# A change to a kernel

A Trainium2 kernel in Tile for eight cores. Each change is traced through the code before it is run; then its result is given, and at the end why.

## The inputs

From the reference program:

~~~python
kernel_name = 'mk_sandwich_d1_jaxref_r8_7c907a'
~~~

The reference program's inputs, by name, type and shape, before any split over the cores:

~~~text
L0_attn_x: bfloat16 [16, 512, 128]
L0_attn_w_qkv: bfloat16 [384, 128]
L0_attn_b_qkv: bfloat16 [384]
L0_attn_w_lepe: bfloat16 [128, 1, 3]
L0_attn_b_lepe: bfloat16 [128]
L0_ffn_gate_w: bfloat16 [8, 128]
L0_ffn_gate_b: bfloat16 [8]
L0_ffn_w1: bfloat16 [8, 256, 128]
L0_ffn_b1: bfloat16 [8, 256]
L0_ffn_w3: bfloat16 [8, 256, 128]
L0_ffn_b3: bfloat16 [8, 256]
L0_ffn_w2: bfloat16 [8, 128, 128]
L0_ffn_b2: bfloat16 [8, 128]
L0_ffn_sw1: bfloat16 [256, 128]
L0_ffn_sb1: bfloat16 [256]
L0_ffn_sw3: bfloat16 [256, 128]
L0_ffn_sb3: bfloat16 [256]
L0_ffn_sw2: bfloat16 [128, 128]
L0_ffn_sb2: bfloat16 [128]
~~~

## The kernel

This version passes the check below. Lines that stand in the diff are not repeated here, as marked.

~~~python
import contextlib
import numpy as np
import ml_dtypes
# ... lines 4 to 12 stand in the diff
    P = 128
    ident = np.eye(P, dtype=np.float32)
    swap = np.zeros((P, P), np.float32)
    for c in range(P):
        swap[c, c ^ 1] = 1.0
    c = np.arange(P)
    m = (c % 8) // 2
    freq = np.exp((2 * m).astype(np.float32) * np.float32(-np.log(10000.0) / 8))
    col = np.arange(512)
    tok = 2 * (col % 256) + col // 256
    ang = tok.astype(np.float32)[None, :] * freq[:, None].astype(np.float32)
    cos = np.cos(ang)
    sin = np.sin(ang) * np.where(c % 2 == 0, -1.0, 1.0)[:, None]
    mask = np.stack([((c % 64) // 8 == i).astype(np.float32) for i in range(8)], 1)
    cws = np.zeros((P, 8, 128), np.float32)
    for e in range(8):
# ... lines 29 to 35 stand in the diff
        o += v.shape[1]
    return np.concatenate(list(parts.values()), 1).astype(ml_dtypes.bfloat16), off
def kernel(tc, ins, outs):
    nc = tc.nc
    V, S, G, T = nc.vector, nc.scalar, nc.gpsimd, nc.tensor
    out = outs[0]
    x = ins["L0_attn_x"]
    cdata, coff = _consts()
    cdram = nc.inline_tensor(cdata, name="kconsts")
    es = contextlib.ExitStack()
    cp = es.enter_context(tc.sbuf_pool(name="cp", bufs=1))
    wp = es.enter_context(tc.sbuf_pool(name="wp", bufs=2))
    pS = es.enter_context(tc.psum_pool(name="pS", bufs=2))
    pU = es.enter_context(tc.psum_pool(name="pU", bufs=1))
    pM = es.enter_context(tc.psum_pool(name="pM", bufs=3))
    def bc(ap, n):
        return ap.unsqueeze(len(ap.shape)).broadcast_to(list(ap.shape) + [n])
    xt = cp.tile([128, 2, 2, 2, 128], BF, name="xt")
    xv = x[:, :, :].rearrange("b (h p t) c -> b h p t c", h=2, t=2)
    K = cp.tile([128, cdata.shape[1]], BF, name="K")
    n1, n2 = coff["cos"][0], coff["cws"][0]
    wq = cp.tile([128, 3, 128], BF, name="wq")
    bq = cp.tile([128, 3], BF, name="bq")
    wl = cp.tile([128, 3], BF, name="wl")
    bl = cp.tile([1, 128], BF, name="bl")
# ... lines 61 to 67 stand in the diff
    nc.sync.dma_start(out=bl[:], in_=ins["L0_attn_b_lepe"][:].rearrange("(o c) -> o c", o=1))
    for h in range(2):
        nc.sync.dma_start(out=xt[:, 1, h], in_=xv[1, h])
    wn = cp.tile([128, 9, 2, 2, 128], BF, name="wn")
    bn = cp.tile([128, 9, 2, 2], BF, name="bn")
    for k, nm in enumerate(("w1", "w3")):
        nc.sync.dma_start(out=wn[:, 0:8, k, :, :],
                          in_=ins["L0_ffn_" + nm][:, :, :].rearrange("e (f s) d -> f e s d", s=2))
        nc.sync.dma_start(out=wn[:, 8, k, :, :],
                          in_=ins["L0_ffn_s" + nm][:, :].rearrange("(f s) d -> f s d", s=2))
    for k, nm in enumerate(("b1", "b3")):
        nc.sync.dma_start(out=bn[:, 0:8, k, :], in_=ins["L0_ffn_" + nm][:, :].rearrange("e (f s) -> f e s", s=2))
        nc.sync.dma_start(out=bn[:, 8, k, :], in_=ins["L0_ffn_s" + nm][:].rearrange("(f s) -> f s", s=2))
    w2n = cp.tile([128, 9, 128], BF, name="w2n")
    nc.sync.dma_start(out=w2n[:, 0:8, :], in_=ins["L0_ffn_w2"][:, :, :].rearrange("e d f -> d e f"))
    nc.sync.dma_start(out=w2n[:, 8, :], in_=ins["L0_ffn_sw2"][:, :])
    nc.sync.dma_start(out=K[:, n2:], in_=cdram[:, n2:])
    gwn = cp.tile([8, 128], BF, name="gwn")
    nc.sync.dma_start(out=gwn[:], in_=ins["L0_ffn_gate_w"][:, :])
    gb = cp.tile([128, 8], BF, name="gb")
    nc.sync.dma_start(out=gb[:], in_=ins["L0_ffn_gate_b"][:].partition_broadcast(128))
    b2a = cp.tile([9, 128], BF, name="b2a")
    nc.sync.dma_start(out=b2a[0:8, :], in_=ins["L0_ffn_b2"][:, :])
    nc.sync.dma_start(out=b2a[8:9, :], in_=ins["L0_ffn_sb2"][:].rearrange("(o f) -> o f", o=1))
    def C(k, lo=0, hi=None):
        o, n = coff[k]
        return K[:, o + lo:o + (n if hi is None else hi)]
    epsc = cp.tile([128, 1], F32, name="epsc")
# ... lines 96 to 101 stand in the diff
    V.memset(xn[:, :, :, :, 127:128], 1.0)
    xnT = cp.tile([128, 2, 2, 258], BF, name="xnT")
    V.memset(xnT[:, :, :, 0:1], 0.0)
    V.memset(xnT[:, :, :, 257:258], 0.0)
    Va = cp.tile([128, 2, 4, 16, 9], BF, name="Va")
    V.memset(Va[:, :, :, :, 8:9], 1.0)
    xTs = [cp.tile([128, 2, 128], BF, name="xTs%d" % i) for i in range(2)]
    for i in range(2):
        V.memset(xTs[i][96:128], 1.0)
    def rstd_pool(st, n):
        r = wp.tile([128, n], F32, name="rp%d" % n)
        G.tensor_scalar(out=r[:], in0=st[:, :, 1], scalar1=1e-5, scalar2=1.0, op0=OP.add, op1=OP.mult)
        G.tensor_tensor(out=r[:], in0=r[:], in1=mh[:, :n], op=OP.pow)
        return r
    def rstd_act(st, n):
        r = wp.tile([128, n], F32, name="ra%d" % n)
        S.activation(r[:], st[:, :, 1], A.Sqrt, bias=epsc[:])
        V.reciprocal(out=r[:], in_=r[:])
        return r
    WQ = cp.tile([128, 6, 128], BF, name="WQ")
    wqp = cp.tile([128, 3, 128], BF, name="wqp")
# ... lines 123 to 128 stand in the diff
        G.tensor_copy(out=wqp[:, 2, 127:128], in_=bq[:, 2:3])
        p = pM.tile([128, 3, 128], BF, name="pmt", tag="pm")
# ... lines 131 to 137 stand in the diff
            G.tensor_scalar(out=dg[:, t, :], in0=C("ident"), scalar1=w3[:, t:t + 1], scalar2=1.0, op0=OP.mult,
                            op1=OP.mult)
        p = pM.tile([128, 3, 128], F32, name="pm", tag="pm")
        for t in range(3):
            T.matmul(p[:, t, :], lhsT=wqp[:, 2, :], rhs=dg[:, t, :], start=True, stop=(t != 1))
            if t == 1:
                T.matmul(p[:, t, :], lhsT=C("e127")[0:1, :], rhs=bl[:], start=False, stop=True)
        V.tensor_copy(out=WQ[:, 3:6, :], in_=p[:])
# ... lines 146 to 159 stand in the diff
        yield
        p = pM.tile([128, 2, 128], BF, name="pmt", tag="pm")
        for t in range(2):
            T.transpose(out=p[:, t, :], in_=xn[:, b, h, t, :], identity=C("ident"))
        V.tensor_copy(out=xnT[:, b, :, 1 + 128 * h:129 + 128 * h], in_=p[:])
        yield
        rhs = xnT[:, b, :, 1 + 128 * h:129 + 128 * h]
        cs, sn = (C(k).rearrange("p (t q) -> p t q", t=2)[:, :, sl] for k in ("cos", "sin"))
        f = {}
        for s in (1, 0):
            p = pM.tile([128, 2, 128], F32, name="pm", tag="pm")
# ... lines 171 to 234 stand in the diff
    gT = cp.tile([128, 8], BF, name="gT")
    wnp = cp.tile([128, 9, 4, 128], BF, name="wnp")
    def ffn_weights():
        for e in range(9):
            w = wn[:, e].rearrange("p k s d -> p (k s) d")
            G.tensor_tensor(out=wnp[:, e, :, 0:127], in0=w[:, :, 0:127], in1=bc(w[:, :, 127], 127), op=OP.subtract)
            G.tensor_copy(out=wnp[:, e, :, 127], in_=bn[:, e].rearrange("p k s -> p (k s)"))
            p = pM.tile([128, 4, 128], BF, name="pmt", tag="pm")
            for q in range(4):
                T.transpose(out=p[:, q, :], in_=wnp[:, e, q, :], identity=C("ident"))
            V.tensor_copy(out=WF[:, e], in_=p[:])
            yield
        for lo, hi in ((0, 5), (5, 9)):
            p = pM.tile([128, 5, 128], BF, name="pmt", tag="pm")
            for e in range(lo, hi):
                T.transpose(out=p[:, e - lo, :], in_=w2n[:, e, :], identity=C("ident"))
            V.tensor_copy(out=W2[:, lo:hi, :], in_=p[:, :hi - lo, :])
            yield
        p = pM.tile([128, 8], BF, name="pmt", tag="pm")
        T.transpose(out=p[:], in_=gwn[:], identity=C("ident")[0:8, 0:8])
# ... lines 255 to 406 stand in the diff
            if not da:
                da = next(a, "end") == "end"
# ... lines 409 to 422 stand in the diff
~~~

## The check

Each version is built for the chip and then run in the instruction-level simulator with its race detector on. The run must end, and the outputs must be finite and agree with the reference within bounds. A version can fail by a data race, a semaphore race, a deadlock, NaN or inf, wrong values, a read of memory that it has not written, or a refusal by the build. The simulator fills memory that was never written with NaN and refuses most reads of bytes that still belong to an earlier tile. Tile gives a tile its slot at its first write; tiles of one tag take their slots in the order in which the code first writes them, while other ready work may be reordered; a deadlock over slots is found when the kernel is built.

## Change 1, to the kernel above

~~~diff
--- before.py
+++ after.py
@@ -4,9 +4,12 @@
 from concourse import mybir
 BF = mybir.dt.bfloat16
 F32 = mybir.dt.float32
+I32 = mybir.dt.int32
 A = mybir.ActivationFunctionType
 OP = mybir.AluOpType
 AX = mybir.AxisListType
+SCALE = float(1.0 / np.sqrt(8.0))
+SAFE_BOUND = 64.0 / SCALE
 def input_shard_spec():
     return {"L0_attn_x": (("core_a", "core_b", "hbm"), None, None)}
 def _consts():
@@ -29,7 +32,8 @@
         cws[e, e, :] = 1.0
     e127 = np.zeros((P, 128), np.float32)
     e127[0, 127] = 1.0
-    parts = dict(ident=ident, swap=swap, mask=mask, e127=e127, cos=cos, sin=sin, cws=cws.reshape(P, 1024))
+    hblk = (c[:, None] // 8 == c[None, :] // 8).astype(np.float32)
+    parts = dict(ident=ident, swap=swap, mask=mask, e127=e127, hblk=hblk, cos=cos, sin=sin, cws=cws.reshape(P, 1024))
     off, o = {}, 0
     for k, v in parts.items():
         off[k] = (o, v.shape[1])
@@ -61,7 +65,7 @@
     nc.sync.dma_start(out=xt[:, 0, 0], in_=xv[0, 0])
     nc.scalar.dma_start(out=wq[:], in_=ins["L0_attn_w_qkv"][:, :].rearrange("(s p) c -> p s c", p=128))
     nc.sync.dma_start(out=xt[:, 0, 1], in_=xv[0, 1])
-    nc.gpsimd.dma_start(out=bq[:], in_=ins["L0_attn_b_qkv"][:].rearrange("(s p) -> p s", p=128))
+    nc.scalar.dma_start(out=bq[:], in_=ins["L0_attn_b_qkv"][:].rearrange("(s p) -> p s", p=128))
     nc.sync.dma_start(out=K[:, :n1], in_=cdram[:, :n1])
     nc.sync.dma_start(out=K[:, n1:n2], in_=cdram[:, n1:n2])
     nc.sync.dma_start(out=wl[:], in_=ins["L0_attn_w_lepe"][:, :, :].rearrange("c o k -> c (o k)"))
@@ -96,6 +100,12 @@
     neg1 = cp.tile([128, 1], F32, name="neg1")
     V.memset(epsc[:], 1e-5)
     V.memset(neg1[:], -1.0)
+    ones = cp.tile([128, 256], BF, name="ones")
+    V.memset(ones[:], 1.0)
+    UP, PO = {}, {}
+    chunks = [(0, 0, (0, 1)), (0, 1, (0, 1)), (1, 0, (0, 1)), (1, 1, (0, 1))]
+    NACT = (0, 2, 4, 6, 8)
+    WARM = 20
     mh = cp.tile([128, 8], F32, name="mh")
     V.memset(mh[:], -0.5)
     xn = cp.tile([128, 2, 2, 2, 128], BF, name="xn")
@@ -123,6 +133,9 @@
     msk = cp.tile([128, 8], F32, name="msk")
     w3 = cp.tile([128, 6], F32, name="w3")
     dg = cp.tile([128, 3, 128], BF, name="dg")
+    safe = cp.tile([128, 1], F32, name="safe")
+    unsafe = cp.tile([1, 1], I32, name="unsafe")
+    a1s = cp.tile([128, 4, 2, 128], BF, name="a1s")
     def attn_weights():
         G.tensor_tensor(out=wqp[:, :, 0:127], in0=wq[:, :, 0:127], in1=bc(wq[:, :, 127], 127), op=OP.subtract)
         G.tensor_scalar(out=wqp[:, 0:2, 127], in0=bq[:, 0:2], scalar1=1.0, scalar2=1.0, op0=OP.add, op1=OP.mult)
@@ -131,7 +144,27 @@
         for s in range(3):
             T.transpose(out=p[:, s, :], in_=wqp[:, s, :], identity=C("ident"))
         S.activation(WQ[:, 0:3, :], p[:], A.Copy)
-        G.tensor_copy(out=msk[:], in_=C("mask"))
+    def bound_scores():
+        ssq = cp.tile([128, 2], F32, name="ssq")
+        junk = cp.tile([128, 128], BF, name="junk")
+        for s in range(2):
+            S.activation(junk[:], wq[:, s, :], A.Square, accum_out=ssq[:, s:s + 1])
+        bsq = cp.tile([128, 2], F32, name="bsq")
+        G.tensor_tensor(out=bsq[:], in0=bq[:, 0:2], in1=bq[:, 0:2], op=OP.mult)
+        ssb = cp.tile([128, 2], BF, name="ssb")
+        G.tensor_tensor(out=ssb[:], in0=bsq[:], in1=ssq[:], op=OP.add)
+        p = pM.tile([128, 2], F32, name="pm", tag="pm")
+        T.matmul(p[:], lhsT=C("hblk"), rhs=ssb[:], start=True, stop=True)
+        S.activation(ssq[:], p[:], A.Sqrt, scale=130.5)
+        G.tensor_scalar(out=ssq[:], in0=ssq[:], scalar1=2.85, scalar2=1.0, op0=OP.add, op1=OP.mult)
+        G.tensor_tensor(out=ssq[:, 0:1], in0=ssq[:, 0:1], in1=ssq[:, 1:2], op=OP.mult)
+        bad = cp.tile([128, 1], BF, name="bad")
+        G.tensor_scalar(out=bad[:], in0=ssq[:, 0:1], scalar1=SAFE_BOUND, scalar2=1.0, op0=OP.is_gt, op1=OP.mult)
+        p = pM.tile([128, 1], F32, name="pm", tag="pm")
+        T.matmul(p[:], lhsT=ones[:, 0:128], rhs=bad[:], start=True, stop=True)
+        V.tensor_scalar(out=safe[:], in0=p[:], scalar1=0.5, scalar2=None, op0=OP.is_lt)
+        V.tensor_scalar(out=unsafe[:], in0=p[0:1, :], scalar1=0.5, scalar2=None, op0=OP.is_gt)
+        G.tensor_scalar(out=msk[:], in0=C("mask"), scalar1=safe[:, 0:1], scalar2=1.0, op0=OP.mult, op1=OP.mult)
     def lepe_weights():
         G.tensor_copy(out=w3[:, 0:3], in_=wl[:])
         for t in range(3):
@@ -146,14 +179,14 @@
         yield
     Qr = cp.tile([128, 2, 2, 256], BF, name="Qr")
     Km = cp.tile([128, 2, 8, 2, 256], BF, name="Km")
-    def front(b, h, use_act):
+    def front(b, h, mode, Qd=None, Kd=None, Vd=None):
         sl = slice(128 * h, 128 * h + 128)
         st6 = wp.tile([128, 2, 6], F32, name="st6")
         st = wp.tile([128, 2, 2], F32, name="st")
         for t in range(2):
             V.bn_stats(out=st6[:, t, :], in_=xt[:, b, h, t, :])
             V.bn_aggr(out=st[:, t, :], in_=st6[:, t, :])
-        r = rstd_act(st, 2) if use_act else rstd_pool(st, 2)
+        r = rstd_act(st, 2) if mode == "first" else rstd_pool(st, 2)
         for t in range(2):
             V.tensor_scalar(out=xn[:, b, h, t, 0:127], in0=xt[:, b, h, t, 0:127], scalar1=st[:, t, 0:1],
                             scalar2=r[:, t:t + 1], op0=OP.subtract, op1=OP.mult)
@@ -171,64 +204,116 @@
             T.matmul(p[:], lhsT=WQ[:, s, :], rhs=rhs, start=True, stop=True)
             ex = wp.tile([128, 2, 128], BF, name="ex")
             S.activation(ex[:], p[:], A.Exp, bias=neg1[:])
-            f[s] = wp.tile([128, 2, 128], BF, name="f")
+            f[s] = wp.tile([128, 2, 128], BF, name="f%d" % s)
             V.scalar_tensor_tensor(out=f[s][:], in0=ex[:], scalar=1.0, in1=p[:], op0=OP.min, op1=OP.max)
-        yield
+            yield
         for s in (1, 0):
             p2 = pM.tile([128, 2, 128], F32, name="pm", tag="pm")
             T.matmul(p2[:], lhsT=C("swap"), rhs=f[s][:], start=True, stop=True)
-            f1 = wp.tile([128, 2, 128], BF, name="f1")
+            f1 = wp.tile([128, 2, 128], BF, name="f1", bufs=4)
             V.tensor_tensor(out=f1[:], in0=f[s][:], in1=cs, op=OP.mult)
-            f2 = wp.tile([128, 2, 128], BF, name="f2")
+            f2 = wp.tile([128, 2, 128], BF, name="f2", bufs=4)
             V.tensor_tensor(out=f2[:], in0=p2[:], in1=sn, op=OP.mult)
-            if s == 1:
+            if s == 0:
+                V.tensor_tensor(out=Qr[:, b, :, sl] if Qd is None else Qd[:, b, :, sl], in0=f1[:], in1=f2[:],
+                                op=OP.add)
+            elif Kd is not None:
+                V.tensor_tensor(out=Kd[:, b, :, sl], in0=f1[:], in1=f2[:], op=OP.add)
+            else:
                 kr = wp.tile([128, 2, 128], BF, name="kr")
                 V.tensor_tensor(out=kr[:], in0=f1[:], in1=f2[:], op=OP.add)
                 for i in range(8):
-                    if i < 2:
-                        V.tensor_scalar(out=Km[:, b, i, :, sl], in0=kr[:], scalar1=msk[:, i:i + 1], scalar2=None,
-                                        op0=OP.mult)
+                    o = Km[:, b, i, :, sl]
+                    if i < 4:
+                        V.tensor_scalar(out=o, in0=kr[:], scalar1=msk[:, i:i + 1], scalar2=None, op0=OP.mult)
+                    elif mode == "first" and i >= 6:
+                        S.activation(o, kr[:], A.Copy, scale=msk[:, i:i + 1])
                     else:
-                        G.tensor_scalar(out=Km[:, b, i, :, sl], in0=kr[:], scalar1=msk[:, i:i + 1], scalar2=1.0,
-                                        op0=OP.mult, op1=OP.mult)
-            else:
-                V.tensor_tensor(out=Qr[:, b, :, sl], in0=f1[:], in1=f2[:], op=OP.add)
+                        G.tensor_scalar(out=o, in0=kr[:], scalar1=msk[:, i:i + 1], scalar2=1.0, op0=OP.mult,
+                                        op1=OP.mult)
             yield
         p = pM.tile([128, 2, 128], F32, name="pm", tag="pm")
         for t in range(2):
             T.matmul(p[:, t, :], lhsT=xnT[:, b, t, 1 + 128 * h:129 + 128 * h], rhs=WQ[:, 2, :], start=True, stop=True)
-        V.tensor_copy(out=Va[:, b, 2 * h:2 * h + 2, :, 0:8], in_=p[:].rearrange("p t (n d) -> p t n d", d=8))
-        yield
-    UP = {}
-    def attention(b, h):
+        pv = p[:].rearrange("p t (n d) -> p t n d", d=8)
+        if Vd is None:
+            V.tensor_scalar(out=Va[:, b, 2 * h:2 * h + 2, :, 0:8], in0=pv, scalar1=safe[:, 0:1], scalar2=None,
+                            op0=OP.mult)
+        else:
+            V.tensor_copy(out=Vd[:, b, 2 * h:2 * h + 2, :, :], in_=pv)
+        yield
+    def guarded_attention():
+        Q2 = cp.tile([128, 2, 2, 256], BF, name="Q2")
+        K2 = cp.tile([128, 2, 2, 256], BF, name="K2")
+        V2 = cp.tile([128, 2, 4, 16, 8], BF, name="V2")
+        for b in range(2):
+            for h in range(2):
+                drain(front(b, h, "slow", Q2, K2, V2))
+        mk = wp.tile([128, 8], F32, name="mk", bufs=1)
+        V.tensor_copy(out=mk[:], in_=C("mask"))
+        for b in range(2):
+            for i in range(8):
+                km = wp.tile([128, 2, 256], BF, name="km")
+                V.tensor_scalar(out=km[:], in0=K2[:, b], scalar1=mk[:, i:i + 1], scalar2=None, op0=OP.mult)
+                for tt in range(2):
+                    rows = slice(64 * tt, 64 * tt + 64)
+                    hd = 8 * tt + i
+                    for ch in range(4):
+                        h, t = ch // 2, ch % 2
+                        s = pM.tile([128, 512], F32, name="pm", tag="pm")
+                        T.matmul(s[:], lhsT=Q2[rows, b, t, 128 * h:128 * h + 128],
+                                 rhs=km[rows].rearrange("p t q -> p (t q)"), start=True, stop=True,
+                                 tile_position=(64 * tt, 0))
+                        nm = wp.tile([128, 2], F32, name="nm")
+                        V.tensor_reduce(out=nm[:, 0:1], in_=s[:], axis=AX.X, op=OP.max)
+                        V.tensor_scalar(out=nm[:, 0:1], in0=nm[:, 0:1], scalar1=-SCALE, scalar2=None, op0=OP.mult)
+                        e = wp.tile([128, 512], BF, name="es")
+                        S.activation(e[:], s[:], A.Exp, scale=SCALE, bias=nm[:, 0:1], accum_out=nm[:, 1:2])
+                        V.reciprocal(out=nm[:, 1:2], in_=nm[:, 1:2])
+                        pt = pM.tile([128, 4, 128], BF, name="pmt", tag="pm")
+                        for j in range(4):
+                            T.transpose(out=pt[:, j, :], in_=e[:, 128 * j:128 * j + 128], identity=C("ident"))
+                        eT = wp.tile([128, 4, 128], BF, name="eT")
+                        V.tensor_copy(out=eT[:], in_=pt[:])
+                        u = pM.tile([128, 8], F32, name="pm", tag="pm")
+                        for j in range(4):
+                            T.matmul(u[:], lhsT=eT[:, j, :], rhs=V2[:, b, 2 * (j % 2) + j // 2, hd, :],
+                                     start=(j == 0), stop=(j == 3))
+                        V.tensor_scalar(out=a1s[:, 2 * b + h, t, 8 * hd:8 * hd + 8], in0=u[:], scalar1=nm[:, 1:2],
+                                        scalar2=None, op0=OP.mult)
+    def attention(cid):
+        b, h, ts = chunks[cid]
+        nt = len(ts)
+        gn = 4 // nt
         sl = slice(128 * h, 128 * h + 128)
         U = pU.tile([128, 2, 16, 9], F32, name="U")
-        for ii in range(4):
+        n, total = 0, 16 * nt * 4
+        for ii in range(8 // gn):
             for kt in range(4):
                 kh, ktt = kt // 2, kt % 2
-                s = pS.tile([128, 2, 2, 2, 128], F32, name="s")
-                for gp in range(2):
+                s = pS.tile([128, 2, gn, nt, 128], F32, name="s")
+                for g in range(gn):
                     for tt in range(2):
                         rows = slice(64 * tt, 64 * tt + 64)
-                        T.matmul(s[:, tt, gp], lhsT=Km[rows, b, 2 * ii + gp, ktt, 128 * kh:128 * kh + 128],
-                                 rhs=Qr[rows, b, :, sl], start=True, stop=True, tile_position=(64 * tt, 0))
-                e = wp.tile([128, 2, 2, 2, 128], BF, name="e", bufs=3)
-                S.activation(e[:], s[:], A.Exp, scale=float(1.0 / np.sqrt(8.0)))
+                        T.matmul(s[:, tt, g], lhsT=Km[rows, b, gn * ii + g, ktt, 128 * kh:128 * kh + 128],
+                                 rhs=Qr[rows, b, ts[0]:ts[0] + nt, sl], start=True, stop=True,
+                                 tile_position=(64 * tt, 0))
+                e = wp.tile([128, 2, gn, nt, 128], BF, name="e", bufs=4)
+                S.activation(e[:], s[:], A.Exp, scale=SCALE)
                 for tt in range(2):
-                    for gp in range(2):
-                        hd = 8 * tt + 2 * ii + gp
-                        for t in range(2):
-                            first = (ii, kt, tt, gp, t) == (0, 0, 0, 0, 0)
-                            last = (ii, kt, tt, gp, t) == (3, 3, 1, 1, 1)
-                            T.matmul(U[:, t, hd, :], lhsT=e[:, tt, gp, t, :], rhs=Va[:, b, kt, hd, :],
-                                     start=first, stop=last)
+                    for g in range(gn):
+                        hd = 8 * tt + gn * ii + g
+                        for t in range(nt):
+                            T.matmul(U[:, t, hd, :], lhsT=e[:, tt, g, t, :], rhs=Va[:, b, kt, hd, :],
+                                     start=(n == 0), stop=(n == total - 1))
+                            n += 1
                 yield
-        rd = wp.tile([128, 2, 16], F32, name="rd")
-        V.reciprocal(out=rd[:], in_=U[:, :, :, 8])
-        a1 = wp.tile([128, 2, 128], F32, name="a1")
-        V.tensor_tensor(out=a1[:].rearrange("p t (n d) -> p t n d", d=8), in0=U[:, :, :, 0:8], in1=bc(rd[:], 8),
+        rd = wp.tile([128, nt, 16], F32, name="rd")
+        V.reciprocal(out=rd[:], in_=U[:, 0:nt, :, 8])
+        a1 = wp.tile([128, nt, 128], F32, name="a1")
+        V.tensor_tensor(out=a1[:].rearrange("p t (n d) -> p t n d", d=8), in0=U[:, 0:nt, :, 0:8], in1=bc(rd[:], 8),
                         op=OP.mult)
-        UP[b, h] = a1
+        UP[cid] = a1
         yield
     WF = cp.tile([128, 9, 4, 128], BF, name="WF")
     W2 = cp.tile([128, 9, 128], BF, name="W2")
@@ -255,152 +340,184 @@
         V.tensor_copy(out=gT[:], in_=p[:])
         yield
     mine = cp.tile([128, 4, 2, 128], BF, name="mine")
-    def post(b, h, tail):
-        ci = 2 * b + h
-        a1 = UP[b, h]
-        p = pM.tile([128, 2, 128], F32, name="pm", tag="pm")
-        for t in range(2):
+    def post(cid):
+        b, h, ts = chunks[cid]
+        nt = len(ts)
+        a1 = UP[cid]
+        p = pM.tile([128, nt, 128], F32, name="pm", tag="pm")
+        for j, t in enumerate(ts):
             o = 1 + 128 * h
             prv = xnT[:, b, 1, o - 1:o + 127] if t == 0 else xnT[:, b, 0, o:o + 128]
             nxt = xnT[:, b, 1, o:o + 128] if t == 0 else xnT[:, b, 0, o + 1:o + 129]
             for tap, l in enumerate((prv, xnT[:, b, t, o:o + 128], nxt)):
-                T.matmul(p[:, t, :], lhsT=l, rhs=WQ[:, 3 + tap, :], start=(tap == 0), stop=(tap == 2))
+                T.matmul(p[:, j, :], lhsT=l, rhs=WQ[:, 3 + tap, :], start=(tap == 0), stop=False)
+            T.matmul(p[:, j, :], lhsT=C("ident"), rhs=a1s[:, 2 * b + h, t, :], start=False, stop=True)
         V.tensor_tensor(out=a1[:], in0=a1[:], in1=p[:], op=OP.add)
-        st6 = wp.tile([128, 2, 6], F32, name="st6b")
-        st = wp.tile([128, 2, 2], F32, name="stb")
-        for t in range(2):
+        yield
+        st6 = wp.tile([128, nt, 6], F32, name="st6b")
+        st = wp.tile([128, nt, 2], F32, name="stb")
+        for t in range(nt):
             V.bn_stats(out=st6[:, t, :], in_=a1[:, t, :])
             V.bn_aggr(out=st[:, t, :], in_=st6[:, t, :])
-        r = rstd_pool(st, 2)
-        yield
-        x2 = wp.tile([128, 2, 128], F32, name="x2")
-        for t in range(2):
+        r = rstd_pool(st, nt)
+        yield
+        x2 = wp.tile([128, nt, 128], F32, name="x2")
+        for t in range(nt):
             V.tensor_scalar(out=a1[:, t, :], in0=a1[:, t, :], scalar1=st[:, t, 0:1], scalar2=r[:, t:t + 1],
                             op0=OP.subtract, op1=OP.mult)
-        V.tensor_tensor(out=x2[:], in0=a1[:], in1=xt[:, b, h], op=OP.add)
-        st6 = wp.tile([128, 2, 6], F32, name="st6b")
-        st = wp.tile([128, 2, 2], F32, name="stb")
-        for t in range(2):
+        V.tensor_tensor(out=x2[:], in0=a1[:], in1=xt[:, b, h, ts[0]:ts[0] + nt], op=OP.add)
+        yield
+        st6 = wp.tile([128, nt, 6], F32, name="st6b")
+        st = wp.tile([128, nt, 2], F32, name="stb")
+        for t in range(nt):
             V.bn_stats(out=st6[:, t, :], in_=x2[:, t, :])
             V.bn_aggr(out=st[:, t, :], in_=st6[:, t, :])
-        r = rstd_pool(st, 2)
-        yield
-        x2n = wp.tile([128, 2, 128], BF, name="x2n")
-        for t in range(2):
+        r = rstd_pool(st, nt)
+        yield
+        x2n = wp.tile([128, nt, 128], BF, name="x2n")
+        for t in range(nt):
             V.tensor_scalar(out=x2n[:, t, :], in0=x2[:, t, :], scalar1=st[:, t, 0:1], scalar2=r[:, t:t + 1],
                             op0=OP.subtract, op1=OP.mult)
-        p = pM.tile([128, 2, 128], BF, name="pmt", tag="pm")
-        for t in range(2):
+        p = pM.tile([128, nt, 128], BF, name="pmt", tag="pm")
+        for t in range(nt):
             T.transpose(out=p[:, t, :], in_=x2n[:, t, :], identity=C("ident"))
-        xB = xTs[ci % 2]
-        V.tensor_copy(out=xB[0:127], in_=p[0:127])
-        xT = wp.tile([128, 2, 128], BF, name="xT")
+        xB = xTs[cid % 2]
+        V.tensor_copy(out=xB[0:127, 0:nt], in_=p[0:127])
+        xT = wp.tile([128, nt, 128], BF, name="xT")
         V.tensor_copy(out=xT[:], in_=p[:])
         yield
-        p = pM.tile([128, 2, 8], F32, name="pm", tag="pm")
-        for t in range(2):
+        p = pM.tile([128, nt, 8], F32, name="pm", tag="pm")
+        for t in range(nt):
             T.matmul(p[:, t, :], lhsT=xT[:, t, :], rhs=gT[:], start=True, stop=True)
-        mx = wp.tile([128, 2], F32, name="mx")
+        mx = wp.tile([128, nt], F32, name="mx")
         V.tensor_reduce(out=mx[:], in_=p[:], axis=AX.X, op=OP.max)
-        lg = wp.tile([128, 2, 8], F32, name="lg")
+        lg = wp.tile([128, nt, 8], F32, name="lg")
         V.tensor_tensor(out=lg[:], in0=p[:], in1=bc(mx[:], 8), op=OP.subtract)
         S.activation(lg[:], lg[:], A.Exp)
-        sm = wp.tile([128, 2], F32, name="sm")
+        yield
+        sm = wp.tile([128, nt], F32, name="sm")
         V.tensor_reduce(out=sm[:], in_=lg[:], axis=AX.X, op=OP.add)
         V.reciprocal(out=sm[:], in_=sm[:])
         V.tensor_tensor(out=lg[:], in0=lg[:], in1=bc(sm[:], 8), op=OP.mult)
-        bi = wp.tile([128, 2, 8], F32, name="bi")
-        V.tensor_tensor(out=bi[:], in0=lg[:], in1=gb[:].unsqueeze(1).broadcast_to([128, 2, 8]), op=OP.add)
-        tp = wp.tile([128, 2, 8], F32, name="tp")
-        for t in range(2):
+        bi = wp.tile([128, nt, 8], F32, name="bi")
+        V.tensor_tensor(out=bi[:], in0=lg[:], in1=gb[:].unsqueeze(1).broadcast_to([128, nt, 8]), op=OP.add)
+        tp = wp.tile([128, nt, 8], F32, name="tp")
+        for t in range(nt):
             V.max(out=tp[:, t, :], in_=bi[:, t, :])
         V.tensor_tensor(out=bi[:], in0=bi[:], in1=bc(tp[:, :, 1], 8), op=OP.is_ge)
-        cw = wp.tile([128, 2, 9], BF, name="cw")
+        cw = wp.tile([128, nt, 9], BF, name="cw")
         V.memset(cw[:, :, 8:9], 1.0)
         V.tensor_tensor(out=cw[:, :, 0:8], in0=lg[:], in1=bi[:], op=OP.mult)
-        p = pM.tile([9, 2, 128], BF, name="pmt", tag="pm")
-        for t in range(2):
+        yield
+        p = pM.tile([9, nt, 128], BF, name="pmt", tag="pm")
+        for t in range(nt):
             T.transpose(out=p[:, t, :], in_=cw[:, t, :], identity=C("ident"))
-        cwT = wp.tile([9, 256], BF, name="cwT")
+        cwT = wp.tile([9, nt * 128], BF, name="cwT")
         V.tensor_copy(out=cwT[:], in_=p[:].rearrange("p a b -> p (a b)"))
-        yield
-        act = wp.tile([128, 9, 256], BF, name="act")
-        for pr in (4, 0, 1, 2, 3):
-            es_ = (2 * pr, 2 * pr + 1) if pr < 4 else (8,)
-            n = len(es_)
-            hp = wp.tile([128, 2, 2, 256], BF, name="hp")
-            for k, e in enumerate(es_):
-                h1 = pM.tile([128, 2, 256], F32, name="pm", tag="pm")
-                for s in range(2):
-                    T.matmul(h1[:, s, :], lhsT=WF[:, e, s, :], rhs=xB[:], start=True, stop=True)
-                h3 = pM.tile([128, 2, 256], F32, name="pm", tag="pm")
-                for s in range(2):
-                    T.matmul(h3[:, s, :], lhsT=WF[:, e, 2 + s, :], rhs=xB[:], start=True, stop=True)
-                h1c = wp.tile([128, 2, 256], BF, name="h1c")
-                if tail or e % 2 == 0:
+        PO[cid] = (x2, xB, cwT)
+        yield
+    def ffn(cid, nact):
+        b, h, ts = chunks[cid]
+        nt = len(ts)
+        x2, xB, cwT = PO[cid]
+        n = 128 * nt
+        un = 2 // nt
+        act = wp.tile([128, 9, n], BF, name="act")
+        units = [(8,)] + [tuple(range(un * u, un * u + un)) for u in range(8 // un)]
+        groups = [units[0:1]] + [units[1 + 2 * g:3 + 2 * g] for g in range(len(units) // 2)]
+        un_i = 0
+        for gi, grp in enumerate(groups):
+            el = [e for u in grp for e in u]
+            ne = len(el)
+            hp = wp.tile([128, 2, 4 // nt, n], BF, name="hp")
+            k = 0
+            for u in grp:
+                m = len(u)
+                h1 = pM.tile([128, 2, m, n], F32, name="pm", tag="pm")
+                for j, e in enumerate(u):
+                    for s in range(2):
+                        T.matmul(h1[:, s, j, :], lhsT=WF[:, e, s, :], rhs=xB[:, 0:nt], start=True, stop=True)
+                h3 = pM.tile([128, 2, m, n], F32, name="pm", tag="pm")
+                for j, e in enumerate(u):
+                    for s in range(2):
+                        T.matmul(h3[:, s, j, :], lhsT=WF[:, e, 2 + s, :], rhs=xB[:, 0:nt], start=True, stop=True)
+                h1c = wp.tile([128, 2, m, n], BF, name="h1c")
+                if un_i % 9 in nact:
                     S.activation(h1c[:], h1[:], A.Copy)
                 else:
                     V.tensor_copy(out=h1c[:], in_=h1[:])
-                V.tensor_tensor(out=hp[:, :, k, :], in0=h3[:], in1=h1c[:], op=OP.mult)
-                if k + 1 < n:
-                    yield
-            gl = wp.tile([128, 2, 256], BF, name="gl")
-            V.tensor_scalar(out=gl[:, :n], in0=hp[:, 0, :n], scalar1=7.0, scalar2=None, op0=OP.min)
-            th = wp.tile([128, 2, 256], BF, name="th")
-            S.activation(th[:, :n], gl[:, :n], A.Tanh, scale=0.851)
-            ll = wp.tile([128, 2, 256], BF, name="ll")
-            V.tensor_scalar(out=ll[:, :n], in0=hp[:, 1, :n], scalar1=-7.0, scalar2=7.0, op0=OP.max, op1=OP.min)
-            if pr < 4:
-                cwp = pM.tile([128, 2, 256], F32, name="pm", tag="pm")
-                for k, e in enumerate(es_):
+                un_i += 1
+                V.tensor_tensor(out=hp[:, :, k:k + m, :], in0=h3[:], in1=h1c[:], op=OP.mult)
+                k += m
+                yield
+            gl = wp.tile([128, 4 // nt, n], BF, name="gl")
+            V.tensor_scalar(out=gl[:, :ne], in0=hp[:, 0, :ne], scalar1=7.0, scalar2=None, op0=OP.min)
+            th = wp.tile([128, 4 // nt, n], BF, name="th")
+            S.activation(th[:, :ne], gl[:, :ne], A.Tanh, scale=0.851)
+            ll = wp.tile([128, 4 // nt, n], BF, name="ll")
+            V.tensor_scalar(out=ll[:, :ne], in0=hp[:, 1, :ne], scalar1=-7.0, scalar2=7.0, op0=OP.max, op1=OP.min)
+            if gi:
+                cwp = pM.tile([128, 4 // nt, n], F32, name="pm", tag="pm")
+                for k, e in enumerate(el):
                     T.matmul(cwp[:, k, :], lhsT=C("cws")[0:9, 128 * e:128 * e + 128], rhs=cwT[:], start=True, stop=True)
                 V.scalar_tensor_tensor(out=ll[:], in0=ll[:], scalar=1.0, in1=cwp[:], op0=OP.add, op1=OP.mult)
             else:
-                V.tensor_scalar(out=ll[:, :n], in0=ll[:, :n], scalar1=1.0, scalar2=None, op0=OP.add)
-            G.tensor_scalar(out=th[:, :n], in0=th[:, :n], scalar1=0.5, scalar2=0.5, op0=OP.mult, op1=OP.add)
-            G.tensor_tensor(out=th[:, :n], in0=th[:, :n], in1=gl[:, :n], op=OP.mult)
-            V.tensor_tensor(out=act[:, 2 * pr:2 * pr + n, :], in0=ll[:, :n], in1=th[:, :n], op=OP.mult)
+                V.tensor_scalar(out=ll[:, :ne], in0=ll[:, :ne], scalar1=1.0, scalar2=None, op0=OP.add)
+            G.tensor_scalar(out=th[:, :ne], in0=th[:, :ne], scalar1=0.5, scalar2=0.5, op0=OP.mult, op1=OP.add)
+            G.tensor_tensor(out=th[:, :ne], in0=th[:, :ne], in1=gl[:, :ne], op=OP.mult)
+            e0 = el[0]
+            V.tensor_tensor(out=act[:, e0:e0 + ne, :], in0=ll[:, :ne], in1=th[:, :ne], op=OP.mult)
             yield
-        p = pM.tile([128, 2, 128], F32, name="pm", tag="pm")
-        for t in range(2):
+        p = pM.tile([128, nt, 128], F32, name="pm", tag="pm")
+        for t in range(nt):
             T.matmul(p[:, t, :], lhsT=cwT[:, 128 * t:128 * t + 128], rhs=b2a[:], start=True, stop=False)
             for e in (8, 0, 1, 2, 3, 4, 5, 6, 7):
                 T.matmul(p[:, t, :], lhsT=act[:, e, 128 * t:128 * t + 128], rhs=W2[:, e, :], start=False, stop=(e == 7))
-        st6 = wp.tile([128, 2, 6], F32, name="st6b")
-        st = wp.tile([128, 2, 2], F32, name="stb")
-        for t in range(2):
+        st6 = wp.tile([128, nt, 6], F32, name="st6b")
+        st = wp.tile([128, nt, 2], F32, name="stb")
+        for t in range(nt):
             V.bn_stats(out=st6[:, t, :], in_=p[:, t, :])
             V.bn_aggr(out=st[:, t, :], in_=st6[:, t, :])
-        r = rstd_pool(st, 2)
-        y = wp.tile([128, 2, 128], F32, name="y")
-        for t in range(2):
+        r = rstd_pool(st, nt)
+        y = wp.tile([128, nt, 128], F32, name="y")
+        for t in range(nt):
             V.tensor_scalar(out=y[:, t, :], in0=p[:, t, :], scalar1=st[:, t, 0:1], scalar2=r[:, t:t + 1],
                             op0=OP.subtract, op1=OP.mult)
-        V.tensor_tensor(out=mine[:, ci], in0=x2[:], in1=y[:], op=OP.add)
-        send(ci)
+        V.tensor_tensor(out=mine[:, 2 * b + h, ts[0]:ts[0] + nt], in0=x2[:], in1=y[:], op=OP.add)
+        send(cid)
         yield
     every = cp.tile([128, 4, 8, 256], BF, name="every")
-    def send(ci):
-        cc.remote_dma_broadcast_einops(every[:, ci], mine[:, ci].rearrange("p t c -> p (t c)"),
-                                       remote_sem=cc.sems[ci], repeat="R p f -> S p R f")
-    def store(ci):
-        b, h = ci // 2, ci % 2
-        cc.wait_inc(cc.sems[ci], 16, acquire=[every[:, ci]])
-        nc.sync.dma_start(out=out[:, :, :].rearrange("(r b) (h p t) c -> b h p r (t c)", b=2, h=2, t=2)[b, h],
-                          in_=every[:, ci])
+    def send(cid):
+        b, h, ts = chunks[cid]
+        lo, hi = 128 * ts[0], 128 * (ts[-1] + 1)
+        ci = 2 * b + h
+        cc.remote_dma_broadcast_einops(every[:, ci, :, lo:hi], mine[:, ci, ts[0]:ts[-1] + 1].rearrange("p t c -> p (t c)"),
+                                       remote_sem=cc.sems[cid], repeat="R p f -> S p R f")
+    def store(cid):
+        b, h, ts = chunks[cid]
+        ci = 2 * b + h
+        cc.wait_inc(cc.sems[cid], 16, acquire=[every[:, ci]])
+        ov = out[:, :, :].rearrange("(r b) (h p t) c -> b h p r t c", b=2, h=2, t=2)[b, h]
+        ev = every[:, ci].rearrange("p r (t c) -> p r t c", t=2)
+        if len(ts) == 2:
+            nc.sync.dma_start(out=ov.rearrange("p r t c -> p r (t c)"), in_=every[:, ci])
+        else:
+            nc.sync.dma_start(out=ov[:, :, ts[0]], in_=ev[:, :, ts[0]])
     def drain(g):
         for _ in g:
             pass
-    def weave(main, side, every=1):
-        done = False
-        for n, _ in enumerate(main):
-            if not done and n % every == 0:
+    def weave(main, side, ratio):
+        done, acc = False, 0.0
+        for _ in main:
+            acc += ratio
+            while acc >= 1.0 and not done:
+                acc -= 1.0
                 done = next(side, "end") == "end"
         if not done:
             drain(side)
     def chain(*gs):
         for g in gs:
-            yield from g
+            yield from (g() if callable(g) else g)
     def par(a, b):
         da = db = False
         while not (da and db):
@@ -409,14 +526,24 @@
             if not db:
                 db = next(b, "end") == "end"
             yield
-    with tc.collective(replica_groups=[list(range(8))], shared_outs=[every[:]], sems=4) as cc:
+    with tc.collective(replica_groups=[list(range(8))], shared_outs=[every[:]], sems=len(chunks)) as cc:
+        G.memset(a1s[:], 0.0)
+        pw = pU.tile([128, 2, 16, 9], F32, name="U")
+        for _ in range(WARM):
+            T.matmul(pw[:].rearrange("p t n d -> p (t n d)")[:, 0:256], lhsT=ones[:, 0:128], rhs=ones[:, 0:256],
+                     start=True, stop=True)
         attn_weights()
-        drain(par(front(0, 0, True), front(0, 1, True)))
-        weave(attention(0, 0), chain(lepe_weights(), front(1, 0, False), front(1, 1, False), ffn_weights()))
-        weave(attention(0, 1), post(0, 0, False))
-        weave(attention(1, 0), post(0, 1, False))
-        weave(attention(1, 1), post(1, 0, False))
-        drain(post(1, 1, True))
-        for ci in range(4):
-            store(ci)
+        bound_scores()
+        drain(par(front(0, 0, "first"), front(0, 1, "first")))
+        bad = nc.values_load(unsafe[0:1, 0:1], min_val=0, max_val=1, skip_runtime_bounds_check_because="0 or 1")
+        with tc.If(bad == 1, preferred_fallthrough_block=False):
+            guarded_attention()
+        weave(attention(0), chain(lepe_weights(), front(1, 0, ""), front(1, 1, ""), ffn_weights()), 2.0)
+        full = lambda c: chain(post(c), lambda: ffn(c, NACT))
+        weave(attention(1), full(0), 1.6)
+        weave(attention(2), full(1), 1.6)
+        weave(attention(3), full(2), 1.6)
+        drain(chain(post(3), lambda: ffn(3, range(9))))
+        for c in range(len(chunks)):
+            store(c)
     es.close()
~~~

### Trace

1. The diff in order.
   - Constants: `SCALE`, `SAFE_BOUND`, and a part `hblk` [128,128] before `cos`.
   - `bq` load moves to the scalar queue.
   - New tiles: `ones`, `safe`, `unsafe`, `a1s`. New tables: `chunks`, `NACT`, `PO`.
   - `bound_scores` writes `msk`, `safe`, `unsafe`; the old `msk` copy goes.
   - `front` takes a mode and destinations; tags `f0`, `f1`, `f2`; yields move.
   - `guarded_attention` under `tc.If`, writing `a1s`.
   - `attention`, `post`, `ffn`, `send`, `store` are indexed by `cid`; `post` adds `a1s` by an identity matmul.
   - Warm-up matmuls on tag `U`; new `weave` ratios.

2. Constants. `c` is `np.arange(P)` when `hblk` is formed, since the later loop uses `e`. `hblk` stands before `cos`, so its columns lie inside `K[:, :n1]`, which one DMA fills. The `ones` memset writes all 256 columns. Every byte read by the new matmuls has a writer.

3. `bound_scores`. `accum_out=ssq[:, s:s + 1]` fills both columns for s = 0, 1. `ssb` is [128,2] bf16, and `hblk` gives p [128,2] fp32. GpSimd touches only SBUF here: `bsq`, `ssb`, `ssq`, `bad`, `msk`. The PSUM reads are on Scalar and Vector, as the Trainium skill's PSUM page requires. `unsafe` is [1,1] int32 from one PSUM row, value 0 or 1. The all-ones matmul gives every partition the same count, so `safe` is one flag copied 128 times. Is `msk` ready before `front`? Its write is traced in `bound_scores()`, ahead of the `par` call, and Tile orders the reads.

4. PSUM space. `s` is 2·2·2·128·4 = 4096 bytes, two banks, twice: 4. `U` is 1152 bytes: 1. `pm` has 3 slots; its largest tiles, among them `h1` [128,2,1,256] and `cwp` [128,2,256], are 2048 bytes each. Total 8 banks, exactly full. In `s`, each `tt` owns 2048 bytes, so the two row tiles write different banks.

5. Warm-up: 20 matmuls write 256 of the 288 fp32 columns of a `U` tile that nobody reads. Its slot is freed after the last matmul; attention(0) then begins with `start=(n == 0)`. Does the stale bit state matter? That start clears the whole bank over all four quadrants, so the first write of every later column overwrites. The count is 4·4·2·2·2 = 128, and `total` is 16·2·4 = 128, so `stop` falls on the last matmul.

6. Tags in `front`. `name="f%d" % s` gives `f1` for s = 1, and the product is also `name="f1", bufs=4`. Here the default tag comes from the name, so f[1] and the products share one tag. Does that stall? Under `par` the first writes are: A f[1], B f[1], then (after the `f0` pair) A product for s=1, B product for s=1, A product for s=0, B product for s=0. With four slots: A f[1] slot 0, B f[1] slot 1, A product slot 2, B product slot 3. The next A product needs slot 0, whose readers are the swap matmul and the s=1 multiply, both earlier. It frees. B likewise.

7. Were the tag to hold the pool default of 2, the A product for s=1 would need a slot while both are held by f[1] tiles whose last readers are the very product instructions, and the build would find a cycle. The tile with the smaller implicit count comes first, and the `bufs=4` request second. No printed line settles how differing requests for a tag combine, so this stays a risk. Shapes and dtype agree, so size is no issue.

8. Other tags of `front`. `ex`, `f0`, `kr` have two slots for two generators. Each `pm` tile is written and consumed before its generator yields. `Km` writes cover i = 0..7: Vector 0–3, Scalar 6–7 in first mode, GpSimd the rest, so every plane is written.

9. `guarded_attention`. Key column 128j has t = j//2 and half j%2; `V2` is indexed 2·(j%2)+j//2, which matches `2 * h` plus t in `front`. Query t, half h goes to `a1s[:, 2 * b + h, t, ...]`; hd = 8·tt+i covers 16 heads. The rotation `s`, `pt`, `u` in three slots releases in order. If the branch is skipped, is `a1s` unwritten? `G.memset(a1s[:], 0.0)` precedes it. If it is taken, `safe` = 0 zeroes `Va` columns 0–7 and `Km`, while column 8 stays 1, so U yields 0 over 512 and the sum is `a1s` alone. Both paths are finite. The slow `front` calls rewrite `xnT` with the same values.

10. `post`. For j: tap 0 starts, taps 1, 2 and the identity add. The j = 1 start clears the bank's bits, but group j = 0 has ended, so its data stays. `x2`, `xB`, `cwT` pass through `PO` and live until `ffn` ends; chunks run in sequence with two buffers each.

11. `ffn` for nt = 2: un = 1, units (8), (0)…(7); groups one plus 9//2 = 4 pairs. First group ne = 1, `act[:, 8:9]`; the middle group el = (2,3) writes `act[:, 2:4]`; the last (6,7). All nine are written before the W2 sum. `h1` and `h3` take two `pm` slots, `cwp` comes after their reads. `full` evaluates `PO` lazily through the lambda, after `post`.

12. `weave(attention(0), ..., 2.0)`: the side chain ends within the weave, before attention(2) needs b = 1 planes. Sends: lo = 0, hi = 256, semaphore `cc.sems[cid]`, four of them, each with one broadcast and one wait of 16, as before. Store uses the two-token branch, with the same slice.

13. Forecast. The riskiest new access on data is the read of `a1s` after a conditional writer, closed by its memset. The remaining doubt is the shared `f1` tag; four slots close it, and an unknown rule on mixed counts could reopen it as a build-time deadlock or refusal. No certain fault was found, so a pass is the likelier result.

Verdict before the run: it passes the check (chance of passing: 66 in 100).

### Result

The version was refused by the build.

~~~text
AssertionError: In a pool, same tags must have the same bufs, align_bytes and offset, but bufs 4 != 2 or align_bytes 32 != 32 or offset None != None for f1
~~~

## Trying a fix

Steps 6 and 7 find the shared tag and leave the mixed counts open. The message settles them: for `f1`, the product's `bufs=4` differs from the pool default of 2 that `name="f%d" % s` takes at s=1. The f tiles need their own tag; products keep four.

~~~diff
--- before.py
+++ after.py
@@ -205,5 +205,5 @@
             ex = wp.tile([128, 2, 128], BF, name="ex")
             S.activation(ex[:], p[:], A.Exp, bias=neg1[:])
-            f[s] = wp.tile([128, 2, 128], BF, name="f%d" % s)
+            f[s] = wp.tile([128, 2, 128], BF, name="fs%d" % s)
             V.scalar_tensor_tensor(out=f[s][:], in0=ex[:], scalar=1.0, in1=p[:], op0=OP.min, op1=OP.max)
             yield
~~~

Tags `fs0` and `fs1` have two slots each, enough for the two generators under `par`; `f1` and `f2` keep four for the products. No other printed tag mixes counts. The rename adds one tag of 512 bytes per slot, 1024 bytes per partition in all, which is small. What stays open is what the refusal hid: the load of `unsafe`, the `tc.If` block and the ACT copy with a pointer scale, none yet built. Chance of passing: 82 in 100.

The patched version passed the check.

The pass confirms that the separate names clear the refusal and that the once hidden rest builds and runs, though not that both arms of `tc.If` were executed; the patched version was not run on a chip. The patch cures the fault for the check, adds no order and gives up only 1024 bytes per partition. Renaming the product tile `f1` instead would also separate the tags.

## Why change 1 failed

The rule comes from the message: within one pool, tiles of one tag must request the same `bufs`, `align_bytes` and `offset`. Here only `bufs` differs. In this kernel a tile without a tag takes its name as tag, which is why the message names `f1`. Before the change the first tile was named "f" and the products `f1` and `f2` carried no `bufs`, so no tag had two counts. The change brought both the name collision and the unequal counts.

On a chip. The build refuses this version, so no program exists and nothing reaches a chip.

The trace in hindsight. Step 6 saw the exact collision. It then assumed four slots for the tag and closed the stall question, without settling how two unequal requests for one tag are treated.

Step 7 left that as an open risk. Step 13 kept a refusal possible but weighed the doubt as something four slots close. A tag's tiles share its `bufs` slots, so two counts in the same `front` call contradict each other. That ranked as a likely refusal, ahead of every runtime question.

Step 9's claim that the slow `front` calls "rewrite `xnT` with the same values" is not borne out. Mode "slow" takes `rstd_pool` where "first" took `rstd_act`, so the b = 0 values may differ in rounding. For b = 1 the slow calls come before the first ordinary write of `xnT`.

To carry over. When a change derives tile names from a loop index or adds `bufs=` to one allocation, expand every name in that pool and compare the counts requested under each resulting tag. Two different counts under one tag are refused by the build, and so are differing `align_bytes` or `offset`.
